# Separating the Pool queue's semaphore waits from its indirect DMAs in the edge-loop gather and scatter-add streams

A Trainium2 kernel in raw Bass, reviewed for correctness before it was run.

## The reference

~~~python
import numpy as np
import jax
import jax.numpy as jnp
def _softmax(x, axis=-1):
    return jax.nn.softmax(x, axis=axis)
def _gelu(x):
    return jax.nn.gelu(x, approximate=True)
def _silu(x):
    return jax.nn.silu(x)
def _sigmoid(x):
    return jax.nn.sigmoid(x)
def _layernorm(x, axis=-1, eps=1e-05):
    m = jnp.mean(x, axis=axis, keepdims=True)
    v = jnp.var(x, axis=axis, keepdims=True)
    return (x - m) / jnp.sqrt(v + eps)
def _scatter_add(tgt, idx, src, axis=0):
    return tgt.at[idx].add(src)
def _segment_sum(src, seg, n):
    return jax.ops.segment_sum(src, seg, n)
kernel_name = 'mk_gnn_preln_d2_gnn_r32_e9fbed'
def setup_inputs(seed: int=0):
    np.random.seed(seed)
    _w = jnp.asarray
    def _rec_inputs():
        import jax
        import jax.numpy as jnp
        _gk = jax.random.key(seed)
        x = -0.0005121 + 1.001 * jax.random.normal(jax.random.fold_in(_gk, 1), (3125, 64), jnp.float32)
        src = jax.random.randint(jax.random.fold_in(_gk, 2), (100000,), 0, 3125, jnp.int32)
        dst = jnp.minimum((3125 * jax.random.uniform(jax.random.fold_in(_gk, 3), (100000,)) ** 2.0).astype(jnp.int32), 99999)
        _o = jnp.argsort(dst, stable=True)
        src = src[_o]
        dst = dst[_o]
        edge_weight = jax.random.uniform(jax.random.fold_in(_gk, 12), (100000,), jnp.float32, 0.0, 0.999998)
        return (x, src, dst, edge_weight)
    x, src, dst, edge_weight = _rec_inputs()
    def _L0_gnn_setup():
        import jax, jax.numpy as jnp
        import numpy as np
        N_NODES = 50000
        N_EDGES = 25000
        D_FEAT = 64
        HIDDEN = 128
        def _ebm(edge_input, t, W1, b1, Wt, bt, W2, b2):
            t_emb = jax.nn.silu(t[:, None] * Wt + bt)
            h = jax.nn.silu(edge_input @ W1 + t_emb + b1)
            return h @ W2 + b2
        key = jax.random.key(seed)
        ks = jax.random.split(key, 8)
        x = jax.random.normal(ks[0], (N_NODES, D_FEAT), dtype=jnp.float32)
        edge_index = jax.random.randint(ks[1], (2, N_EDGES), 0, N_NODES, dtype=jnp.int64)
        t = jax.random.uniform(ks[2], (N_EDGES,), dtype=jnp.float32)
        s1 = 1.0 / np.sqrt(2 * D_FEAT)
        s2 = 1.0 / np.sqrt(HIDDEN)
        W1 = jax.random.normal(ks[3], (2 * D_FEAT, HIDDEN), dtype=jnp.float32) * s1
        b1 = jnp.zeros((HIDDEN,), dtype=jnp.float32)
        Wt = jax.random.normal(ks[4], (1, HIDDEN), dtype=jnp.float32)
        bt = jnp.zeros((HIDDEN,), dtype=jnp.float32)
        W2 = jax.random.normal(ks[5], (HIDDEN, 2 * D_FEAT), dtype=jnp.float32) * s2
        b2 = jnp.zeros((2 * D_FEAT,), dtype=jnp.float32)
        return {'x': x, 'edge_index': edge_index, 't': t, 'W1': W1, 'b1': b1, 'Wt': Wt, 'bt': bt, 'W2': W2, 'b2': b2}
    _L0_gnn_all = _L0_gnn_setup()
    _L0_gnn_in = {k: v for k, v in _L0_gnn_all.items() if k in ('W1', 'b1', 'Wt', 'bt', 'W2', 'b2')}
    del _L0_gnn_all
    def _L1_gnn_setup():
        import jax, jax.numpy as jnp
        import numpy as np
        N_NODES = 50000
        N_EDGES = 25000
        IN_DIM = 64
        OUT_DIM = 64
        ALPHA = 0.2
        key = jax.random.key(seed)
        k1, k2, k3, k4 = jax.random.split(key, 4)
        x = jax.random.normal(k1, (N_NODES, IN_DIM), dtype=jnp.float32)
        edge_index = jax.random.randint(k2, (2, N_EDGES), 0, N_NODES, dtype=jnp.int64)
        W = jax.random.normal(k3, (OUT_DIM, IN_DIM), dtype=jnp.float32) * (1.0 / np.sqrt(IN_DIM))
        a = jax.random.normal(k4, (1, 2 * OUT_DIM), dtype=jnp.float32) * (1.0 / np.sqrt(2 * OUT_DIM))
        return {'x': x, 'edge_index': edge_index, 'W': W, 'a': a}
    _L1_gnn_all = _L1_gnn_setup()
    _L1_gnn_in = {k: v for k, v in _L1_gnn_all.items() if k in ('W', 'a')}
    del _L1_gnn_all
    return {'x': x, 'src': src, 'dst': dst, 'edge_weight': edge_weight, 'L0_gnn_W1': _L0_gnn_in['W1'], 'L0_gnn_b1': _L0_gnn_in['b1'], 'L0_gnn_Wt': _L0_gnn_in['Wt'], 'L0_gnn_bt': _L0_gnn_in['bt'], 'L0_gnn_W2': _L0_gnn_in['W2'], 'L0_gnn_b2': _L0_gnn_in['b2'], 'L1_gnn_W': _L1_gnn_in['W'], 'L1_gnn_a': _L1_gnn_in['a']}
def reference(x, src, dst, edge_weight, L0_gnn_W1, L0_gnn_b1, L0_gnn_Wt, L0_gnn_bt, L0_gnn_W2, L0_gnn_b2, L1_gnn_W, L1_gnn_a):
    import jax
    import jax.numpy as jnp
    def _L0_gnn_ref(x, edge_index, t, W1, b1, Wt, bt, W2, b2):
        import jax, jax.numpy as jnp
        import numpy as np
        N_NODES = 50000
        N_EDGES = 25000
        D_FEAT = 64
        HIDDEN = 128
        def _ebm(edge_input, t, W1, b1, Wt, bt, W2, b2):
            t_emb = jax.nn.silu(t[:, None] * Wt + bt)
            h = jax.nn.silu(edge_input @ W1 + t_emb + b1)
            return h @ W2 + b2
        row, col = (edge_index[0], edge_index[1])
        edge_input = jnp.concatenate([x[row], x[col]], axis=1)
        edge_output = _ebm(edge_input, t, W1, b1, Wt, bt, W2, b2)
        d = edge_output.shape[1] // 2
        src_update = edge_output[:, :d]
        tgt_update = edge_output[:, d:]
        update = jnp.concatenate([src_update, tgt_update], axis=0)
        idx = jnp.concatenate([row, col], axis=0)
        return jax.ops.segment_sum(update, idx, num_segments=x.shape[0])
    def _L1_gnn_ref(x, edge_index, W, a):
        import jax, jax.numpy as jnp
        import numpy as np
        N_NODES = 50000
        N_EDGES = 25000
        IN_DIM = 64
        OUT_DIM = 64
        ALPHA = 0.2
        num_nodes = x.shape[0]
        h = x @ W.T
        src, dst = (edge_index[0], edge_index[1])
        a_src = a[0, :OUT_DIM]
        a_dst = a[0, OUT_DIM:]
        e = jax.nn.leaky_relu(h[src] @ a_src + h[dst] @ a_dst, ALPHA)
        seg_max = jax.ops.segment_max(e, src, num_segments=num_nodes)
        exp_e = jnp.exp(e - seg_max[src])
        denom = jax.ops.segment_sum(exp_e, src, num_segments=num_nodes)
        attention = exp_e / denom[src]
        h_prime = jax.ops.segment_sum(attention[:, None] * h[src], dst, num_segments=num_nodes)
        return jax.nn.elu(h_prime)
    edge_index = jnp.stack([src, dst])
    h = jnp.maximum(_layernorm(x, axis=-1), 0.0)
    x = x + _L0_gnn_ref(h, edge_index, edge_weight, L0_gnn_W1, L0_gnn_b1, L0_gnn_Wt, L0_gnn_bt, L0_gnn_W2, L0_gnn_b2)
    h = jnp.maximum(_layernorm(x, axis=-1), 0.0)
    x = x + _L1_gnn_ref(h, edge_index, L1_gnn_W, L1_gnn_a)
    return x
_drawn_inputs = setup_inputs
def setup_inputs(seed=0):
    import zlib
    import numpy as np
    out = dict(_drawn_inputs(seed))
    spreads = {'L0_gnn_b1': (0.0, 0.1), 'L0_gnn_bt': (0.0, 0.1), 'L0_gnn_b2': (0.0, 0.1)}
    factors = {'L1_gnn_a': 8.0}
    for name, (base, spread) in spreads.items():
        noise = np.random.default_rng([zlib.crc32(name.encode()), seed]).standard_normal(out[name].shape)
        drawn = base * np.exp(spread * noise) if base else spread * noise
        out[name] = jnp.asarray(drawn.astype(out[name].dtype))
    for name, factor in factors.items():
        out[name] = (out[name] * factor).astype(out[name].dtype)
    return out
~~~

## The kernel before

This version passed the check below.

~~~python
from contextlib import ExitStack
import numpy as np
import concourse.bass as bass
from concourse import mybir
P = 128
F32 = mybir.dt.float32
I32 = mybir.dt.int32
ALU = mybir.AluOpType
ACT = mybir.ActivationFunctionType
AX_X = mybir.AxisListType.X
EPS = 1e-5
SLOPE = 0.2
FAR = 1e30
BANK = 512
def build(nc, x, src, dst, edge_weight, W1, b1, Wt, bt, W2, b2, W, a, identity, below, spare, out):
    N, D = x.shape
    E = src.shape[0]
    H = W1.shape[1]
    NT = (N + P - 1) // P
    REST = N - (NT - 1) * P
    EP = max(k for k in range(1, P + 1) if E % k == 0)
    ET = E // EP
    U = 4
    G = ET // U
    R = G // 2
    W_ROW = H + 1
    assert ET == U * G and G == 2 * R and U * H == BANK and U * EP <= BANK and R >= 3 and 2 * D == H
    acc_src = nc.dram_tensor("acc_src", (N + EP, W_ROW), F32, kind="Internal").ap()
    acc_dst = nc.dram_tensor("acc_dst", (N + EP, W_ROW), F32, kind="Internal").ap()
    pairs = nc.dram_tensor("pairs", (N * N + EP, 1), F32, kind="Internal").ap()
    table_p = nc.dram_tensor("table_p", (N, H), F32, kind="Internal").ap()
    table_q = nc.dram_tensor("table_q", (N, H), F32, kind="Internal").ap()
    def rows(t):
        return P if t < NT - 1 else REST
    with ExitStack() as ctx:
        def sb(name, shape, dt=F32):
            return ctx.enter_context(nc.sbuf_tensor(name, shape, dt))
        def sem(name):
            return ctx.enter_context(nc.semaphore(name))
        ident = sb("ident", [P, P])
        x_sb = sb("x_sb", [P, NT, D])
        w2_sb = sb("w2_sb", [H, 2 * D])
        b2_row = sb("b2_row", [P, 2 * D])
        w_sb = sb("w_sb", [D, D])
        a_row = sb("a_row", [P, 2 * D])
        stats = sb("stats", [P, NT, 6])
        mean_var = sb("mean_var", [P, NT, 2])
        std = sb("std", [P, NT, 1])
        rstd = sb("rstd", [P, NT, 1])
        h_sb = sb("h_sb", [P, NT, D])
        psum = [ctx.enter_context(nc.psum_tensor(f"ps{i}", [P, BANK], F32)) for i in range(8)]
        loaded = sem("loaded")
        dve_step = sem("dve_step")
        zeros_set = sem("zeros_set")
        tail_set = sem("tail_set")
        zeroed = sem("zeroed")
        std_ready = sem("std_ready")
        var_ready = sem("var_ready")
        h_ready = sem("h_ready")
        hT_ready = sem("hT_ready")
        hT_used = sem("hT_used")
        pq_ready = sem("pq_ready")
        pq_copied = sem("pq_copied")
        stored = [sem("stored_0"), sem("stored_1")]
        class Chain:
            def __init__(self):
                self.n = 0
            def __call__(self, eng, ins):
                self.n += 1
                ins.then_inc(dve_step, 1)
                eng.wait_ge(dve_step, self.n)
        chain = Chain()
        def layer_norm(dve, step, rows_in, which):
            for t in range(NT):
                last = dve.bn_stats(stats[:, t, :], rows_in[:, t, :])
            step(dve, last)
            for t in range(NT):
                last = dve.bn_aggr(mean_var[:, t, :], stats[:, t, :])
            step(dve, last)
            dve.tensor_scalar(mean_var[:, :, 1:2], mean_var[:, :, 1:2], EPS, None,
                              ALU.add).then_inc(var_ready, 1)
            dve.wait_ge(std_ready, 1 + which)
            step(dve, dve.reciprocal(rstd[:, :, :], std[:, :, :]))
            step(dve, dve.tensor_tensor(h_sb[:, :, :], rows_in[:, :, :],
                                        mean_var[:, :, 0:1].to_broadcast([P, NT, D]), ALU.subtract))
            step(dve, dve.tensor_tensor(h_sb[:, :, :], h_sb[:, :, :],
                                        rstd[:, :, :].to_broadcast([P, NT, D]), ALU.mult))
            dve.tensor_scalar(h_sb[:, :, :], h_sb[:, :, :], 0.0, None, ALU.max).then_inc(h_ready, 1)
        with ExitStack() as early:
            def esb(name, shape, dt=F32):
                return early.enter_context(nc.sbuf_tensor(name, shape, dt))
            zeros = esb("zeros", [P, N])
            w1a = esb("w1a", [D + 1, H])
            w1b = esb("w1b", [D, H])
            hT = esb("hT", [D + 1, NT, P])
            pq = esb("pq", [P, 2, 2, H])
            with nc.Block() as block:
                def copy_pq(dve, t):
                    dve.wait_ge(pq_ready, t + 1)
                    if t >= 2:
                        dve.wait_ge(stored[t % 2], 32 * (t // 2))
                    dve.tensor_copy(pq[:, t % 2, :, :].rearrange("p a h -> p (a h)"),
                                    psum[2 + t % 2][:, 0:2 * H]).then_inc(pq_copied, 1)
                @block.sync
                def _(sp):
                    full = (NT - 1) * P
                    sp.wait_ge(tail_set, 1)
                    loads = [
                        (x_sb[:, 0:NT - 1, :], x[0:full, :].rearrange("(t p) d -> p t d", p=P)),
                        (x_sb[0:REST, NT - 1, :], x[full:N, :]),
                        (ident[:, :], identity),
                        (w1a[0:D, :], W1[0:D, :]),
                        (w1a[D:D + 1, :], b1.rearrange("(o n) -> o n", o=1)),
                        (w1b[:, :], W1[D:2 * D, :]),
                        (w2_sb[:, :], W2),
                        (b2_row[:, :], b2.rearrange("(o n) -> o n", o=1).to_broadcast([P, 2 * D])),
                        (w_sb[:, :], W),
                        (a_row[:, :], a.to_broadcast([P, 2 * D])),
                    ]
                    for to, of in loads:
                        sp.dma_start(to, of).then_inc(loaded, 16)
                    assert len(loads) == 10
                    for t in range(NT):
                        n = rows(t)
                        sp.wait_ge(pq_copied, t + 1)
                        sp.dma_start(table_p[t * P:t * P + n, :], pq[0:n, t % 2, 0, :]).then_inc(stored[t % 2], 16)
                        sp.dma_start(table_q[t * P:t * P + n, :], pq[0:n, t % 2, 1, :]).then_inc(stored[t % 2], 16)
                    sp.wait_ge(stored[0], 32 * ((NT + 1) // 2))
                    sp.wait_ge(stored[1], 32 * (NT // 2))
                @block.gpsimd
                def _(pool):
                    pool.memset(zeros[:, :], 0.0).then_inc(zeros_set, 1)
                @block.scalar
                def _(act):
                    act.wait_ge(zeros_set, 1)
                    n = 0
                    for k in range(N // EP):
                        act.dma_start(pairs[k * EP * N:(k + 1) * EP * N, :].rearrange("(p c) o -> p (c o)", p=EP),
                                      zeros[0:EP, :]).then_inc(zeroed, 16)
                        n += 1
                    for acc in (acc_src, acc_dst):
                        for k in range((N + EP) // EP):
                            act.dma_start(acc[k * EP:(k + 1) * EP, :], zeros[0:EP, 0:W_ROW]).then_inc(zeroed, 16)
                            n += 1
                    act.dma_start(pairs[N * N:N * N + EP, :], zeros[0:EP, 0:1]).then_inc(zeroed, 16)
                    n += 1
                    act.wait_ge(var_ready, 1)
                    nc.scalar.activation(std[:, :, :], mean_var[:, :, 1:2], ACT.Sqrt).then_inc(std_ready, 1)
                    act.wait_ge(zeroed, 16 * n)
                @block.vector
                def _(dve):
                    dve.memset(x_sb[:, NT - 1, :], 0.0).then_inc(tail_set, 1)
                    dve.memset(hT[D:D + 1, :, :], 1.0)
                    dve.wait_ge(loaded, 160)
                    layer_norm(dve, chain, x_sb, 0)
                    for t in range(NT):
                        dve.wait_ge(hT_ready, t + 1)
                        dve.tensor_copy(hT[0:D, t, :], psum[t % 2][0:D, 0:P]).then_inc(hT_used, 1)
                        if t >= 1:
                            copy_pq(dve, t - 1)
                    copy_pq(dve, NT - 1)
                @block.tensor
                def _(pe):
                    pe.wait_ge(loaded, 160)
                    pe.wait_ge(h_ready, 1)
                    for t in range(NT + 1):
                        if t < NT:
                            if t >= 2:
                                pe.wait_ge(hT_used, t - 1)
                            pe.transpose(psum[t % 2][0:D, 0:P], h_sb[:, t, :], ident[:, :]).then_inc(hT_ready, 1)
                        if t >= 1:
                            u = t - 1
                            pe.wait_ge(hT_used, u + 1)
                            if u >= 2:
                                pe.wait_ge(pq_copied, u - 1)
                            pe.matmul(psum[2 + u % 2][:, 0:H], hT[:, u, :], w1a[:, :], start=True, stop=True)
                            pe.matmul(psum[2 + u % 2][:, H:2 * H], hT[0:D, u, :], w1b[:, :],
                                      start=True, stop=True).then_inc(pq_ready, 1)
        with ExitStack() as mid:
            def msb(name, shape, dt=F32):
                return mid.enter_context(nc.sbuf_tensor(name, shape, dt))
            src_all = msb("src_all", [EP, ET], I32)
            dst_all = msb("dst_all", [EP, ET], I32)
            t_all = msb("t_all", [EP, ET])
            wt_row = msb("wt_row", [EP, H])
            bt_row = msb("bt_row", [EP, H])
            lower = msb("lower", [EP, EP])
            spare_sb = msb("spare_sb", [EP, 3])
            key_i = msb("key_i", [EP, 2, 2, U], I32)
            key_f = msb("key_f", [EP, 2, 3, U])
            temb = msb("temb", [EP, 2, U, H])
            t_now = msb("t_now", [EP, 2, U])
            rows_p = msb("rows_p", [EP, 2, U, H])
            rows_q = msb("rows_q", [EP, 2, U, H])
            equal = msb("equal", [EP, 2, 6, U, EP])
            counts = msb("counts", [EP, 2, 6, U])
            move = msb("move", [EP, 2, 3, U])
            to_row = msb("to_row", [EP, 2, 3, U], I32)
            hid = msb("hid", [EP, 2, U, H])
            sums = msb("sums", [EP, 2, 2, U, W_ROW])
            counted = msb("counted", [EP, 2, U])
            edges_loaded = sem("edges_loaded")
            keys_ready = sem("keys_ready")
            temb_in = sem("temb_in")
            temb_out = sem("temb_out")
            keys_turned = sem("keys_turned")
            equal_ready = sem("equal_ready")
            rows_ready = sem("rows_ready")
            pre_ready = sem("pre_ready")
            hid_ready = sem("hid_ready")
            summed = sem("summed")
            sums_ready = sem("sums_ready")
            fetched = [sem("fetched_0"), sem("fetched_1")]
            added_src = sem("added_src")
            added_dst = sem("added_dst")
            added_pair = sem("added_pair")
            key_step = sem("key_step")
            pre_step = sem("pre_step")
            KEY_STEPS = 7
            def rounds(eng, work):
                work(0)
                with eng.Fori(1, R - 1) as r:
                    work(r)
                work(R - 1)
            def known(r, n):
                return isinstance(r, int) and r == n
            with nc.Block() as block:
                @block.sync
                def _(sp):
                    for to, of in (
                        (src_all[:, :], src.rearrange("(p i) -> p i", p=EP)),
                        (dst_all[:, :], dst.rearrange("(p i) -> p i", p=EP)),
                        (t_all[:, :], edge_weight.rearrange("(p i) -> p i", p=EP)),
                        (wt_row[:, :], Wt.to_broadcast([EP, H])),
                        (bt_row[:, :], bt.rearrange("(o n) -> o n", o=1).to_broadcast([EP, H])),
                        (lower[:, :], below),
                        (spare_sb[:, :], spare),
                    ):
                        sp.dma_start(to, of).then_inc(edges_loaded, 16)
                @block.gpsimd
                def _(pool):
                    def fetch(r, q):
                        g = r * 2 + q
                        pool.wait_ge(keys_ready, g + 1)
                        if not known(r, 0):
                            pool.wait_ge(hid_ready, g - 1)
                        for u in range(U):
                            for k, table, to in ((0, table_p, rows_p), (1, table_q, rows_q)):
                                pool.indirect_dma_start(
                                    to[:, q, u, :], None, table,
                                    bass.IndirectOffsetOnAxis(ap=key_i[:, q, k, u:u + 1], axis=0),
                                ).then_inc(fetched[q], 16)
                    def add(r, q):
                        g = r * 2 + q
                        pool.wait_ge(rows_ready, g + 1)
                        pool.wait_ge(sums_ready, g + 1)
                        for u in range(U):
                            for k, (onto, rows_in, done) in enumerate((
                                (acc_src, sums[:, q, 0, u, :], added_src),
                                (acc_dst, sums[:, q, 1, u, :], added_dst),
                                (pairs, counted[:, q, u:u + 1], added_pair),
                            )):
                                if not (known(r, 0) and q == u == 0):
                                    pool.wait_ge(done, (g * U + u) * 16)
                                pool.indirect_dma_start(
                                    onto, bass.IndirectOffsetOnAxis(ap=to_row[:, q, k, u:u + 1], axis=0),
                                    rows_in, None, compute_op=ALU.add,
                                ).then_inc(done, 16)
                    fetch(0, 0)
                    def work(r):
                        fetch(r, 1)
                        add(r, 0)
                        if not known(r, R - 1):
                            fetch(r + 1, 0)
                        add(r, 1)
                    rounds(pool, work)
                    for done in (added_src, added_dst, added_pair):
                        pool.wait_ge(done, 16 * ET)
                @block.vector
                def _(dve):
                    dve.wait_ge(edges_loaded, 7 * 16)
                    def keys(r, q):
                        g = r * 2 + q
                        def step(k, ins):
                            ins.then_inc(key_step, 1)
                            dve.wait_ge(key_step, g * KEY_STEPS + k)
                        cols = bass.ds(r * (2 * U) + q * U, U)
                        if not (isinstance(r, int) and r == 0):
                            for done in (added_src, added_dst, added_pair):
                                dve.wait_ge(done, (g - 1) * (U * 16))
                            dve.wait_ge(summed, g - 1)
                        dve.tensor_copy(key_i[:, q, 0, :], src_all[:, cols])
                        dve.tensor_copy(key_i[:, q, 1, :], dst_all[:, cols])
                        step(1, dve.tensor_copy(t_now[:, q, :], t_all[:, cols]))
                        dve.tensor_copy(key_f[:, q, 0:2, :], key_i[:, q, :, :]).then_inc(keys_ready, 1)
                        for u in range(U):
                            last = dve.scalar_tensor_tensor(temb[:, q, u, :], wt_row[:, :], t_now[:, q, u:u + 1],
                                                            bt_row[:, :], ALU.mult, ALU.add)
                        last.then_inc(temb_in, 1)
                        dve.wait_ge(temb_in, g + 1)
                        step(2, dve.scalar_tensor_tensor(key_f[:, q, 2, :], key_f[:, q, 0, :], float(N),
                                                         key_f[:, q, 1, :], ALU.mult, ALU.add))
                        dve.tensor_tensor(move[:, q, :, :], spare_sb[:, :].unsqueeze(2).to_broadcast([EP, 3, U]),
                                          key_f[:, q, :, :], ALU.subtract)
                        dve.wait_ge(keys_turned, g + 1)
                        for k in range(2):
                            last = dve.tensor_tensor(
                                equal[:, q, k, :, :],
                                psum[2 * k + q][0:EP, 0:U * EP].rearrange("p (u e) -> p u e", u=U),
                                key_f[:, q, k, :].unsqueeze(2).to_broadcast([EP, U, EP]), ALU.is_equal)
                        last.then_inc(equal_ready, 1)
                        dve.wait_ge(equal_ready, g + 1)
                        dve.tensor_tensor(equal[:, q, 2, :, :], equal[:, q, 0, :, :], equal[:, q, 1, :, :], ALU.mult)
                        step(3, dve.tensor_tensor(
                            equal[:, q, 3:5, :, :].rearrange("p k u e -> p (k u) e"),
                            equal[:, q, 0:2, :, :].rearrange("p k u e -> p (k u) e"),
                            lower[:, :].unsqueeze(1).to_broadcast([EP, 2 * U, EP]), ALU.mult))
                        step(4, dve.tensor_tensor(equal[:, q, 5, :, :], equal[:, q, 3, :, :], equal[:, q, 1, :, :],
                                                  ALU.mult))
                        step(5, dve.tensor_reduce(counts[:, q, :, :].rearrange("p k u -> p (k u)"),
                                                  equal[:, q, :, :, :].rearrange("p k u e -> p (k u) e"),
                                                  AX_X, ALU.add))
                        step(6, dve.scalar_tensor_tensor(move[:, q, :, :], counts[:, q, 3:6, :], 0.5,
                                                         move[:, q, :, :], ALU.is_gt, ALU.mult))
                        dve.tensor_tensor(to_row[:, q, :, :], move[:, q, :, :], key_f[:, q, :, :], ALU.add)
                        dve.tensor_copy(sums[:, q, :, :, H], counts[:, q, 0:2, :])
                        step(7, dve.tensor_copy(counted[:, q, :], counts[:, q, 2, :]))
                        dve.sem_inc(rows_ready, 1)
                    def before_silu(r, q):
                        g = r * 2 + q
                        dve.wait_ge(fetched[q], (r + 1) * (2 * U * 16))
                        dve.tensor_tensor(rows_p[:, q, :, :], rows_p[:, q, :, :], rows_q[:, q, :, :],
                                          ALU.add).then_inc(pre_step, 1)
                        dve.wait_ge(pre_step, g + 1)
                        dve.wait_ge(temb_out, g + 1)
                        dve.tensor_tensor(rows_p[:, q, :, :], rows_p[:, q, :, :], temb[:, q, :, :],
                                          ALU.add).then_inc(pre_ready, 1)
                    keys(0, 0)
                    def work(r):
                        keys(r, 1)
                        before_silu(r, 0)
                        if not known(r, R - 1):
                            keys(r + 1, 0)
                        before_silu(r, 1)
                    rounds(dve, work)
                @block.scalar
                def _(act):
                    def silu_time(r, q):
                        g = r * 2 + q
                        act.wait_ge(temb_in, g + 1)
                        nc.scalar.activation(temb[:, q, :, :], temb[:, q, :, :], ACT.Silu).then_inc(temb_out, 1)
                    def silu_hidden(r, q):
                        g = r * 2 + q
                        act.wait_ge(pre_ready, g + 1)
                        if not known(r, 0):
                            act.wait_ge(summed, g - 1)
                        nc.scalar.activation(hid[:, q, :, :], rows_p[:, q, :, :], ACT.Silu).then_inc(hid_ready, 1)
                    def take_sums(r, q):
                        g = r * 2 + q
                        act.wait_ge(summed, g + 1)
                        if not known(r, 0):
                            act.wait_ge(added_src, (g - 1) * (U * 16))
                            act.wait_ge(added_dst, (g - 1) * (U * 16))
                        for k in range(2):
                            last = nc.scalar.copy(sums[:, q, k, :, 0:H],
                                                  psum[4 + 2 * k + q][0:EP, :].rearrange("p (u h) -> p u h", u=U))
                        last.then_inc(sums_ready, 1)
                    silu_time(0, 0)
                    def work(r):
                        silu_time(r, 1)
                        silu_hidden(r, 0)
                        take_sums(r, 0)
                        if not known(r, R - 1):
                            silu_time(r + 1, 0)
                        silu_hidden(r, 1)
                        take_sums(r, 1)
                    rounds(act, work)
                @block.tensor
                def _(pe):
                    def turn_keys(r, q):
                        g = r * 2 + q
                        pe.wait_ge(keys_ready, g + 1)
                        for k in range(2):
                            for u in range(U):
                                last = pe.transpose(psum[2 * k + q][0:EP, u * EP:(u + 1) * EP],
                                                    key_f[:, q, k, u:u + 1].to_broadcast([EP, EP]),
                                                    ident[0:EP, 0:EP])
                        last.then_inc(keys_turned, 1)
                    def sum_equal(r, q):
                        g = r * 2 + q
                        pe.wait_ge(equal_ready, g + 1)
                        pe.wait_ge(hid_ready, g + 1)
                        if not known(r, 0):
                            pe.wait_ge(sums_ready, g - 1)
                        for k in range(2):
                            for u in range(U):
                                last = pe.matmul(psum[4 + 2 * k + q][0:EP, u * H:(u + 1) * H],
                                                 equal[:, q, k, u, :], hid[:, q, u, :], start=True, stop=True)
                        last.then_inc(summed, 1)
                    turn_keys(0, 0)
                    def work(r):
                        turn_keys(r, 1)
                        sum_equal(r, 0)
                        if not known(r, R - 1):
                            turn_keys(r + 1, 0)
                        sum_equal(r, 1)
                    rounds(pe, work)
        x1 = sb("x1", [P, NT, D])
        hh = sb("hh", [P, NT, D])
        from_src = sb("from_src", [P, NT])
        nodes_summed = sem("nodes_summed")
        sT_ready = sem("sT_ready")
        sT_used = sem("sT_used")
        up_ready = sem("up_ready")
        up_used = sem("up_used")
        NP = NT * P
        CH = [(c, min(BANK, NP - c)) for c in range(0, NP, BANK)]
        late = ctx.enter_context(ExitStack())
        s2_row = sb("s2_row", [P, NP])
        with ExitStack() as back:
            def bsb(name, shape, dt=F32):
                return back.enter_context(nc.sbuf_tensor(name, shape, dt))
            s_sb = bsb("s_sb", [P, 2, NT, W_ROW])
            sT = bsb("sT", [P, 2, 2, P])
            h2T = bsb("h2T", [D, NT, P])
            hhT = bsb("hhT", [D, NP])
            wT = bsb("wT", [D, D])
            a_col = bsb("a_col", [D, 1])
            a_rep = bsb("a_rep", [D, P])
            scored = bsb("scored", [P, NT, D])
            tails_set = sem("tails_set")
            col_loaded = sem("col_loaded")
            rep_ready = sem("rep_ready")
            wT_ready = sem("wT_ready")
            wT_used = sem("wT_used")
            h2T_ready = sem("h2T_ready")
            h2T_used = sem("h2T_used")
            hh_ready = sem("hh_ready")
            hh_used = sem("hh_used")
            hhT_ready = sem("hhT_ready")
            hhT_used = sem("hhT_used")
            s2_ready = sem("s2_ready")
            s2_used = sem("s2_used")
            with nc.Block() as block:
                @block.sync
                def _(sp):
                    full = (NT - 1) * P
                    sp.wait_ge(tails_set, 1)
                    for k, acc in enumerate((acc_src, acc_dst)):
                        sp.dma_start(s_sb[:, k, 0:NT - 1, :],
                                     acc[0:full, :].rearrange("(t p) w -> p t w", p=P)).then_inc(nodes_summed, 16)
                        sp.dma_start(s_sb[0:REST, k, NT - 1, :], acc[full:N, :]).then_inc(nodes_summed, 16)
                    sp.dma_start(a_col[:, :], a[0:1, D:2 * D].rearrange("o d -> d o"),
                                 allow_slow_non_contiguous=True).then_inc(col_loaded, 16)
                @block.vector
                def _(dve):
                    dve.memset(s_sb[:, :, NT - 1, :], 0.0).then_inc(tails_set, 1)
                    dve.wait_ge(nodes_summed, 64)
                    for t in range(NT):
                        dve.wait_ge(up_ready, t + 1)
                        chain(dve, dve.tensor_tensor(x1[:, t, :], psum[2 + t % 2][:, 0:D], x_sb[:, t, :], ALU.add))
                        dve.sem_inc(up_used, 1)
                        for k in range(2):
                            chain(dve, dve.scalar_tensor_tensor(
                                x1[:, t, :], b2_row[:, k * D:(k + 1) * D], s_sb[:, k, t, H:H + 1], x1[:, t, :],
                                ALU.mult, ALU.add))
                    layer_norm(dve, chain, x1, 1)
                    dve.wait_ge(col_loaded, 16)
                    dve.tensor_copy(a_rep[:, :], a_col[:, 0:1].to_broadcast([D, P])).then_inc(rep_ready, 1)
                    dve.wait_ge(wT_ready, 1)
                    dve.tensor_copy(wT[:, :], psum[4][0:D, 0:D]).then_inc(wT_used, 1)
                    for t in range(NT):
                        dve.wait_ge(h2T_ready, t + 1)
                        dve.tensor_copy(h2T[:, t, :], psum[t % 2][0:D, 0:P]).then_inc(h2T_used, 1)
                    for t in range(NT):
                        dve.wait_ge(hh_ready, t + 1)
                        dve.tensor_copy(hh[:, t, :], psum[2 + t % 2][:, 0:D]).then_inc(hh_used, 1)
                    dve.wait_ge(hh_used, NT)
                    chain(dve, dve.tensor_tensor(scored[:, :, :], hh[:, :, :],
                                                 a_row[:, 0:D].unsqueeze(1).to_broadcast([P, NT, D]), ALU.mult))
                    chain(dve, dve.tensor_reduce(from_src[:, :], scored[:, :, :], AX_X, ALU.add))
                @block.scalar
                def _(act):
                    for t in range(NT):
                        act.wait_ge(sT_ready, t + 1)
                        if t >= 2:
                            act.wait_ge(up_ready, t - 1)
                        nc.scalar.copy(sT[:, t % 2, :, :], psum[t % 2][:, 0:2 * P].rearrange("p (k n) -> p k n", k=2))\
                            .then_inc(sT_used, 1)
                    act.wait_ge(var_ready, 2)
                    nc.scalar.activation(std[:, :, :], mean_var[:, :, 1:2], ACT.Sqrt).then_inc(std_ready, 1)
                    for c, (lo, n) in enumerate(CH):
                        act.wait_ge(hhT_ready, c + 1)
                        nc.scalar.copy(hhT[:, lo:lo + n], psum[4 + c % 2][0:D, 0:n]).then_inc(hhT_used, 1)
                    for c, (lo, n) in enumerate(CH):
                        act.wait_ge(s2_ready, c + 1)
                        nc.scalar.copy(s2_row[:, lo:lo + n], psum[6 + c % 2][:, 0:n]).then_inc(s2_used, 1)
                @block.tensor
                def _(pe):
                    pe.wait_ge(nodes_summed, 64)
                    for t in range(NT + 1):
                        if t < NT:
                            if t >= 2:
                                pe.wait_ge(sT_used, t - 1)
                            for k in range(2):
                                last = pe.transpose(psum[t % 2][:, k * P:(k + 1) * P], s_sb[:, k, t, 0:H], ident[:, :])
                            last.then_inc(sT_ready, 1)
                        if t >= 1:
                            u = t - 1
                            pe.wait_ge(sT_used, u + 1)
                            if u >= 2:
                                pe.wait_ge(up_used, u - 1)
                            for k in range(2):
                                last = pe.matmul(psum[2 + u % 2][:, 0:D], sT[:, u % 2, k, :],
                                                 w2_sb[:, k * D:(k + 1) * D], start=(k == 0), stop=(k == 1))
                            last.then_inc(up_ready, 1)
                    pe.transpose(psum[4][0:D, 0:D], w_sb[:, :], ident[0:D, 0:D]).then_inc(wT_ready, 1)
                    pe.wait_ge(h_ready, 2)
                    for t in range(NT):
                        if t >= 2:
                            pe.wait_ge(h2T_used, t - 1)
                        pe.transpose(psum[t % 2][0:D, 0:P], h_sb[:, t, :], ident[:, :]).then_inc(h2T_ready, 1)
                    pe.wait_ge(wT_used, 1)
                    pe.wait_ge(h2T_used, NT)
                    for t in range(NT):
                        if t >= 2:
                            pe.wait_ge(hh_used, t - 1)
                        pe.matmul(psum[2 + t % 2][:, 0:D], h2T[:, t, :], wT[:, :], start=True, stop=True)\
                            .then_inc(hh_ready, 1)
                    for c, (lo, n) in enumerate(CH):
                        if c >= 2:
                            pe.wait_ge(hhT_used, c - 1)
                        pe.matmul(psum[4 + c % 2][0:D, 0:n], wT[:, :],
                                  h2T[:, :, :].rearrange("d t p -> d (t p)")[:, lo:lo + n], start=True, stop=True)\
                            .then_inc(hhT_ready, 1)
                    pe.wait_ge(rep_ready, 1)
                    for c, (lo, n) in enumerate(CH):
                        pe.wait_ge(hhT_used, c + 1)
                        if c >= 2:
                            pe.wait_ge(s2_used, c - 1)
                        pe.matmul(psum[6 + c % 2][:, 0:n], a_rep[:, :], hhT[:, lo:lo + n], start=True, stop=True)\
                            .then_inc(s2_ready, 1)
        cnt = sb("cnt", [P, 2, N])
        score = sb("score", [P, 2, N])
        best = sb("best", [P, 2, 4])
        total = sb("total", [P, 2, 2])
        gain = sb("gain", [P, 2, D])
        low = sb("low", [D, NP])
        act_out = sb("act_out", [D, NP])
        y = sb("y", [P, NT, D])
        cnt_loaded = [sem("cnt_loaded_0"), sem("cnt_loaded_1")]
        best_ready = sem("best_ready")
        weights_ready = sem("weights_ready")
        gain_ready = sem("gain_ready")
        spread = sem("spread")
        low_ready = sem("low_ready")
        exp_ready = sem("exp_ready")
        elu_ready = sem("elu_ready")
        yT_ready = sem("yT_ready")
        y_ready = sem("y_ready")
        scored_all = sem("scored_all")
        lrelu_ready = sem("lrelu_ready")
        written = sem("written")
        CN = [(lo, min(BANK, N - lo)) for lo in range(0, N, BANK)]
        assert len(CN) <= 7
        with nc.Block() as block:
            @block.sync
            def _(sp):
                for t in range(NT):
                    n = rows(t)
                    if t >= 2:
                        sp.wait_ge(gain_ready, t - 1)
                    sp.dma_start(cnt[0:n, t % 2, :],
                                 pairs[t * P * N:(t * P + n) * N, :].rearrange("(p d) o -> p (d o)", p=n))\
                        .then_inc(cnt_loaded[t % 2], 16)
                full = (NT - 1) * P
                sp.wait_ge(y_ready, NT)
                sp.dma_start(out[0:full, :].rearrange("(t p) d -> p t d", p=P), y[:, 0:NT - 1, :]).then_inc(written, 16)
                sp.dma_start(out[full:N, :], y[0:REST, NT - 1, :]).then_inc(written, 16)
                sp.wait_ge(written, 32)
            @block.vector
            def _(dve):
                def largest(t):
                    n, q = rows(t), t % 2
                    dve.wait_ge(cnt_loaded[q], 16 * (t // 2 + 1))
                    if t >= 2:
                        dve.wait_ge(spread, t - 1)
                    chain(dve, dve.tensor_scalar(score[0:n, q, :], cnt[0:n, q, :], 0.0, -FAR, ALU.is_equal, ALU.mult))
                    chain(dve, dve.tensor_tensor_reduce(score[0:n, q, :], score[0:n, q, :], s2_row[0:n, 0:N], 1.0,
                                                        -3.0 * FAR, ALU.add, ALU.max, best[0:n, q, 0:1]))
                    chain(dve, dve.tensor_tensor(best[0:n, q, 1:2], best[0:n, q, 0:1], from_src[0:n, t:t + 1], ALU.add))
                    chain(dve, dve.tensor_scalar(best[0:n, q, 2:3], best[0:n, q, 1:2], -SLOPE, None, ALU.mult))
                    dve.scalar_tensor_tensor(best[0:n, q, 3:4], best[0:n, q, 1:2], -1.0, best[0:n, q, 2:3],
                                             ALU.mult, ALU.min).then_inc(best_ready, 1)
                def leaky(t):
                    n, q = rows(t), t % 2
                    dve.wait_ge(scored_all, t + 1)
                    dve.scalar_tensor_tensor(score[0:n, q, :], score[0:n, q, :], SLOPE, score[0:n, q, :],
                                             ALU.mult, ALU.max).then_inc(lrelu_ready, 1)
                def weigh(t):
                    n, q = rows(t), t % 2
                    dve.wait_ge(weights_ready, t + 1)
                    chain(dve, dve.tensor_tensor_reduce(score[0:n, q, :], score[0:n, q, :], cnt[0:n, q, :], 1.0,
                                                        0.0, ALU.mult, ALU.add, total[0:n, q, 0:1]))
                    chain(dve, dve.tensor_scalar(total[0:n, q, 0:1], total[0:n, q, 0:1], 0.5, None, ALU.max))
                    chain(dve, dve.reciprocal(total[0:n, q, 1:2], total[0:n, q, 0:1]))
                    dve.tensor_scalar(gain[0:n, q, :], hh[0:n, t, :], total[0:n, q, 1:2], None,
                                      ALU.mult).then_inc(gain_ready, 1)
                largest(0)
                leaky(0)
                for t in range(NT):
                    if t + 1 < NT:
                        largest(t + 1)
                    weigh(t)
                    if t + 1 < NT:
                        leaky(t + 1)
                dve.wait_ge(spread, NT)
                dve.memset(act_out[:, N:NP], 0.0)
                for c, (lo, n) in enumerate(CN):
                    dve.tensor_scalar(low[:, lo:lo + n], psum[c][0:D, 0:n], 0.0, None, ALU.min).then_inc(low_ready, 1)
                for c, (lo, n) in enumerate(CN):
                    dve.wait_ge(exp_ready, c + 1)
                    chain(dve, dve.tensor_scalar(low[:, lo:lo + n], low[:, lo:lo + n], -1.0, None, ALU.add))
                    dve.scalar_tensor_tensor(act_out[:, lo:lo + n], psum[c][0:D, 0:n], 0.0, low[:, lo:lo + n],
                                             ALU.max, ALU.add).then_inc(elu_ready, 1)
                for t in range(NT):
                    dve.wait_ge(yT_ready, t + 1)
                    dve.tensor_tensor(y[:, t, :], psum[t % 2][:, 0:D], x1[:, t, :], ALU.add).then_inc(y_ready, 1)
            @block.scalar
            def _(act):
                for t in range(NT):
                    n, q = rows(t), t % 2
                    act.wait_ge(best_ready, t + 1)
                    nc.scalar.activation(score[0:n, q, :], score[0:n, q, :], ACT.Identity,
                                         bias=from_src[0:n, t:t + 1]).then_inc(scored_all, 1)
                    act.wait_ge(lrelu_ready, t + 1)
                    nc.scalar.activation(score[0:n, q, :], score[0:n, q, :], ACT.Exp, bias=best[0:n, q, 3:4])\
                        .then_inc(weights_ready, 1)
                for c, (lo, n) in enumerate(CN):
                    act.wait_ge(low_ready, c + 1)
                    nc.scalar.activation(low[:, lo:lo + n], low[:, lo:lo + n], ACT.Exp).then_inc(exp_ready, 1)
            @block.tensor
            def _(pe):
                for t in range(NT):
                    n, q = rows(t), t % 2
                    pe.wait_ge(gain_ready, t + 1)
                    for c, (lo, m) in enumerate(CN):
                        last = pe.matmul(psum[c][0:D, 0:m], gain[0:n, q, :], score[0:n, q, lo:lo + m],
                                         start=(t == 0), stop=(t == NT - 1))
                    last.then_inc(spread, 1)
                pe.wait_ge(elu_ready, len(CN))
                for t in range(NT):
                    if t >= 2:
                        pe.wait_ge(y_ready, t - 1)
                    pe.transpose(psum[t % 2][:, 0:D], act_out[:, t * P:(t + 1) * P], ident[0:D, 0:D])\
                        .then_inc(yT_ready, 1)
INPUTS = ["x", "src", "dst", "edge_weight", "L0_gnn_W1", "L0_gnn_b1", "L0_gnn_Wt", "L0_gnn_bt", "L0_gnn_W2",
          "L0_gnn_b2", "L1_gnn_W", "L1_gnn_a"]
def constants(N, E):
    rows = max(k for k in range(1, P + 1) if E % k == 0)
    p = np.arange(rows)
    return {
        "identity": np.eye(P, dtype=np.float32),
        "below": np.tril(np.ones((rows, rows), np.float32), -1),
        "spare": np.stack([N + p, N + p, N * N + p], 1).astype(np.float32),
    }
def kernel(**inputs):
    import concourse.bacc as bacc
    from concourse.bass_utils import run_bass_kernel_spmd
    arrays = {name: np.ascontiguousarray(inputs[name]) for name in INPUTS}
    N, D = arrays["x"].shape
    arrays |= constants(N, arrays["src"].shape[0])
    nc = bacc.Bacc("TRN2", target_bir_lowering=False, num_devices=1)
    feeds, args = {}, []
    for name, value in arrays.items():
        feeds[f"in_{name}"] = value
        args.append(nc.dram_tensor(f"in_{name}", value.shape, mybir.dt.from_np(value.dtype), kind="ExternalInput").ap())
    args.append(nc.dram_tensor("out_x", (N, D), F32, kind="ExternalOutput").ap())
    build(nc, *args)
    got = run_bass_kernel_spmd(nc, [feeds], core_ids=[0])
    return got.results[0]["out_x"]
~~~

## The change

The Pool engine issues every indirect gather and accumulating scatter of the edge loop, each behind waits whose thresholds are register expressions inside `Fori`. The change places a small sequencer instruction, an increment of a new semaphore `pool_passed`, between the waits and the DMA that follows. The waits then complete as a step of their own before the descriptor-generating instruction is reached. No data path, address or existing threshold changes.

~~~diff
--- before.py
+++ after.py
@@ -213,8 +213,9 @@
             fetched = [sem("fetched_0"), sem("fetched_1")]
             added_src = sem("added_src")
             added_dst = sem("added_dst")
             added_pair = sem("added_pair")
+            pool_passed = sem("pool_passed")
             key_step = sem("key_step")
             pre_step = sem("pre_step")
             KEY_STEPS = 7
             def rounds(eng, work):
@@ -238,13 +239,16 @@
                     ):
                         sp.dma_start(to, of).then_inc(edges_loaded, 16)
                 @block.gpsimd
                 def _(pool):
+                    def apart(pool):
+                        pool.sem_inc(pool_passed, 1)
                     def fetch(r, q):
                         g = r * 2 + q
                         pool.wait_ge(keys_ready, g + 1)
                         if not known(r, 0):
                             pool.wait_ge(hid_ready, g - 1)
+                        apart(pool)
                         for u in range(U):
                             for k, table, to in ((0, table_p, rows_p), (1, table_q, rows_q)):
                                 pool.indirect_dma_start(
                                     to[:, q, u, :], None, table,
@@ -261,8 +265,9 @@
                                 (pairs, counted[:, q, u:u + 1], added_pair),
                             )):
                                 if not (known(r, 0) and q == u == 0):
                                     pool.wait_ge(done, (g * U + u) * 16)
+                                    apart(pool)
                                 pool.indirect_dma_start(
                                     onto, bass.IndirectOffsetOnAxis(ap=to_row[:, q, k, u:u + 1], axis=0),
                                     rows_in, None, compute_op=ALU.add,
                                 ).then_inc(done, 16)
~~~

## The check

The check is the build for the chip, then a run in the instruction-level simulator with its race detector on. The run must end, and the outputs must be finite and agree with the reference within bounds. The ways it can end:

A. it passes
B. a data race: two accesses to the same memory (SBUF, PSUM or DRAM) that nothing orders, a PSUM bank conflict among them
C. a semaphore race: a wait that different increments can meet, or an increment or clear that is not ordered with a wait and can change what the wait sees
D. deadlock or hang: instructions wait on each other for ever, whether the build finds the cycle, the simulator stops, or the run times out
E. NaN or inf turns up in an output or on the way
F. wrong values: finite, but they differ from the reference by more than the check allows
G. a read of memory that was never written or still holds another tile's data, or an access out of bounds
H. the build refuses the kernel: no space, an operand or instruction that the hardware rules do not allow, or a check of the builder such as low-precision accumulation
I. the chip stops the program with an error

## The review, before the run

The change adds one semaphore and one helper, `pool.sem_inc(pool_passed, 1)`. It is called once per `fetch` and before each scatter in `add` that has a `done` wait. No access pattern, tile or wait threshold is altered.

**Trip counts.** E = 100000 gives EP = 125, ET = 800, U = 4, G = 200 and R = 100. `fetch` runs 200 times: `fetch(0, 0)`, `fetch(r, 1)` on all 100 rounds, and `fetch(r + 1, 0)` on 99. That is 200 increments. `add` runs 200 times with 12 scatters each, and the three with `known(r, 0) and q == u == 0` skip both the wait and the increment. That is 2397 more, so `pool_passed` ends at 2597. `added_src` already reaches 16 * 800 = 12800, so the new value breaks no range that the old version respected.

**Who waits on `pool_passed`.** Nothing does. No wait can be met by the wrong increment, and no engine can block on the new semaphore. All its increments come from one in-order Pool stream. Other semaphores already end with increments that no wait consumes, such as the last ones of `s2_used`.

**Whether the waits still guard the DMAs.** This is the main suspicion. If a wait was carried by the DMA before, it may now be carried by the increment. The Pool sequencer still cannot pass that instruction until the wait is met, so the DMA comes later in the same stream.

The old version already relied on this. In `fetch`, only the first of eight gathers directly follows the waits, and the other seven inherit the order. In `add`, `rows_ready` and `sums_ready` are waited for once ahead of twelve scatters. The race detector accepted both.

**Whether the increment is a false completion signal.** The Trainium skill's PSUM page warns that an increment on a sequencer-only instruction does not show that earlier engine work has finished. It would matter if another engine read data after waiting on `pool_passed`, and none does. Data completion still comes from `.then_inc(fetched[q], 16)` and `.then_inc(done, 16)` on the DMAs.

**Legality.** `sem_inc` after a wait with a register threshold is already used in a `Fori` body. On VectorE, `step(7, ...)` waits on `key_step` with a value built from `g`, and `dve.sem_inc(rows_ready, 1)` follows. The new calls have the same form on Pool, with an immediate of 1. A wait always stands between the previous DMA and the increment, so the increment does not directly follow a DMA that counts by 16. Whether the builder accepts the call on the Pool engine is the place deserving least trust, and nothing in the code suggests a difference.

**Semaphore budget.** All semaphores are opened on `ctx` and stay live. There are roughly 65 with the new one, against 256 per core.

**Buffers reused in flight.** `rows_p` and `rows_q` are refilled only after `hid_ready` reaches g - 1, which covers group g - 2 on the same parity. The increment comes after that wait. `to_row`, `sums` and `counted` are rewritten after `added_*` reach (g - 1) * 64, which is all scatters up to group g - 2. Both are unchanged.

**Scatter serialisation.** Each accumulate waits for `(g * U + u) * 16` on its own accumulator's semaphore, so at most one accumulate per accumulator is in flight. The increment sits after that wait and before the DMA, so the order holds.

**Deadlock.** No wait is added. `fetch(r, 1)`, `add(r, 0)`, `fetch(r + 1, 0)`, `add(r, 1)` keep their order against VectorE, ScalarE and TensorE. The final waits on `16 * ET` are still met.

**Python scope.** `apart` is defined inside the Pool block before `fetch` and `add`, and its parameter merely shadows the outer `pool`. In the loop body `known(r, 0)` is false for a register `r`, so wait and increment are always emitted together.

**Numerics, PSUM and memory.** None is touched. Results should equal those of the version that passed.

Chances: A 92%, B 1%, C 2%, D 1.5%, E 0.3%, F 0.7%, G 0.5%, H 1.5%, I 0.5%.

Forecast: A

## The result

The version passed the check.

## An earlier try

An earlier version of this change deadlocked:

~~~text
DeadlockException: Deadlock detected!
simulate(): machine quiescent with 25 timeline(s) still parked — deadlock:
  core 0 I-1170: parked on SemWait { wait: SyncWait { sync_type: semaphore, id: 127, ant_name: Some("added_src"), wait_mode: sem_ge_imm, wait_value: Some(64), wait_reg: None }, receive_overhead_ns: 11 }
  core 0 I-1426: parked on SemWait { wait: SyncWait { sync_type: semaphore, id: 116, ant_name: Some("temb_in"), wait_mode: sem_ge_imm, wait_value: Some(3), wait_reg: None }, receive_overhead_ns: 8 }
  core 0 I-1428: parked on DeviceAcquire { device: Engine { engine: Activation, component: WAIT_STAGE }, role: OTHER, parts: DeviceParts { mask: 65535, mode: 0 } }
  core 0 I-1430: parked on DeviceAcquire { device: Engine { engine: Activation, component: WAIT_STAGE }, role: OTHER, parts: DeviceParts { mask: 65535, mode: 0 } }
  core 0 I-1431: parked on DeviceAcquire { device: Engine { engine: Activation, component: WAIT_STAGE }, role: OTHER, parts: DeviceParts { mask: 65535, mode: 0 } }
  core 0 I-1433: parked on DeviceAcquire { device: Engine { engine: Activation, component: WAIT_STAGE }, role: OTHER, parts: DeviceParts { mask: 65535, mode: 0 } }
[cut]
~~~

From that version to this one:

~~~diff
--- before.py
+++ after.py
@@ -266,7 +266,8 @@
                             )):
                                 if not (known(r, 0) and q == u == 0):
                                     pool.wait_ge(done, (g * U + u) * 16)
-                                    pool.indirect_dma_start(
+                                    apart(pool)
+                                pool.indirect_dma_start(
                                     onto, bass.IndirectOffsetOnAxis(ap=to_row[:, q, k, u:u + 1], axis=0),
                                     rows_in, None, compute_op=ALU.add,
                                 ).then_inc(done, 16)
~~~

## Which parts matter

Each of these was run through the same check:

- the change without its part at lines 247 to 247 (from `for u in range(U):`) of the kernel before: passed the check

## Why

**What decides.** The kernel without any `apart` call passed. The version with both calls passed, and so did the version with only the call before the scatters. The simulator result therefore does not depend on the increment in `fetch`. A version with only the call in `fetch` and the scatters outside the `if` was not run, but the kernel before shows that the design passes with neither.

**The new semaphore.** `pool.sem_inc(pool_passed, 1)` raises a counter that no line waits on. It comes from one stream, 200 + 2397 = 2597 times. With no waiter, there is no wait that a wrong increment could satisfy, and no engine that could starve on it.

**The waits still come before the DMAs.** In `fetch`, `apart(pool)` follows `pool.wait_ge(keys_ready, g + 1)` and the `hid_ready` wait, and precedes the gathers. In `add` it follows `pool.wait_ge(done, (g * U + u) * 16)` and precedes the scatter. Each DMA therefore comes later than its wait in one Pool stream, as in the kernel before. Completion is still signalled only by `.then_inc(fetched[q], 16)` and `.then_inc(done, 16)`.

**The scatter count.** Each accumulator gets G * U = 200 * 4 = 800 scatters, each adding 16, so it ends at 12800. That meets `pool.wait_ge(done, 16 * ET)`. Before scatter number g * U + u, exactly that many earlier scatters exist, so the threshold is reachable and only one accumulate per accumulator is in flight. This holds only if the first scatter is issued although its wait is skipped. The dedented `pool.indirect_dma_start(` does that.

**The slip that broke it.** In the earlier try the DMA stood inside `if not (known(r, 0) and q == u == 0):`. The condition was meant for the wait alone.

- In `add(0, 0)` at u = 0 all three scatters were dropped, so the three counters stayed at 0.
- At u = 1, Pool reaches `wait_ge(done, (0 * 4 + 1) * 16)`, that is `added_src` >= 16. The only increments of `added_src` come from scatters behind this wait in the same stream. Pool waits for itself.
- On VectorE, `work(0)` later calls `keys(1, 0)`. There g = 1 * 2 + 0 = 2, and the wait is for (2 - 1) * 64 = 64. The holder is Pool, still at its wait for 16. The printed `added_src` wait with value 64 fits this. An immediate 64 also occurs on Pool in `add(0, 1)`, but Pool never gets that far.
- On ScalarE, `work(0)` calls `silu_time(1, 0)`, which waits for `temb_in` >= 3. The holder is VectorE: the third increment lies in `keys(1, 0)`, after the wait for 64. The printed `temb_in` wait with value 3 fits.

The earlier try also lacked `apart(pool)` in `add`. That is not the cause, because the kernel before lacked it too and passed.

**Not settled.** The Pool wait for 16 is not among the printed lines, so the root of the chain is counted from the code rather than read from the message. No run above shows that either increment is needed for anything. The earlier try with only the DMA moved out of the `if` was not run.

## On a chip

No chip run is shown, so whether an increment between a wait and a Pool DMA changes anything on silicon is open. By the Trainium skill's page "PSUM — Partial Sum Buffer", an increment on a sequencer-only instruction does not by itself signal that earlier engine work is complete, so `pool_passed` must not be used as such a signal for work that Pool has not waited for; the code has no waiter on it. Its final value of 2597 stays below the 12800 that `added_src` already reaches.

## The review in hindsight

The forecast was right. The step that decided it was noticing that nothing waits on `pool_passed`, together with the observation that every DMA still follows its wait in the same Pool stream. The trip counts are correct: 200 increments from `fetch`, 2400 - 3 = 2397 from `add`, 2597 in all. The count of 65 semaphores also agrees with the code.

One step was right but not written out. The Deadlock paragraph says "The final waits on `16 * ET` are still met" without deriving it, and the Trip counts paragraph says that the first three scatters "skip both the wait and the increment" without adding that the scatters themselves must stay outside the `if`. The earlier try failed exactly there. Multiplying out 200 * 4 scatters per accumulator and checking the first threshold, 16 at u = 1, against the scatter at u = 0 would have closed that point from the indentation alone.

Legality of `sem_inc` on Pool was rightly named as resting on the VectorE form; the pass settles it for this build and simulator.

## What to carry to other kernels

When a line is inserted under an `if` that skips a first-trip wait, check by indentation that the guarded instruction itself is still issued on that trip. In a self-counted chain, where each wait is met by the previous DMA's own increment, one dropped first DMA makes the second wait unreachable and stops every engine behind it. Count issued increments against the first threshold and the last. A semaphore without waiters leaves no wait unmet, but an increment on a sequencer-only instruction must not be read as completion of earlier engine work that its engine has neither waited for nor drained.
